# Graph network layer: edge gather, per-node scatter sums, layer normalisation

A Trainium2 kernel in raw Bass, and a series of changes to it. Each change is traced through the code, then its result is given.

Edges are processed in C chunks of P * J = 128 * 25, pipelined so that stage c runs the 25 tiles of chunk c, finishes the payload of chunk c + 1 and begins chunk c + 2. GpSimd gathers source rows; the tensor engine takes destination rows into `ps_x` by one-hot matmuls, accumulates window sums of `parts` in `ps_w`, and accumulates each tile's `spread` against `hi_hot` in `ps_src`. The vector engine builds the other one-hots and the payload pieces and adds each window from `ps_w` to `dst_sum`, while the scalar engine builds `node_of_dst` and fills parts of the split payload. All order between engines comes from semaphores; `hi_hot` is a ring of ten slots governed by `hi_hot_ready` and `hi_hot_free`. After the last chunk the sums are transposed, averaged and layer-normalised.

## The inputs

The reference program's inputs, by name, type and shape:

~~~text
x: float32 [12500, 16]
src: int32 [400000]
dst: int32 [400000]
edge_attr_16: float32 [400000, 16]
edge_attr_2: float32 [400000, 2]
L0_gnn_dt: float32 [1]
L0_gnn_g: float32 [1]
~~~

## The kernel

This version passes the check below. Parts that the changes do not touch are left out, as marked.

~~~python
import concourse.bass as bass
from concourse import mybir
from contextlib import ExitStack
def gnn_kernel(nc, x, src, dst, edge_attr_16, edge_attr_2, dt_in, g_in, out):
    f32, bf16, f16, i32 = mybir.dt.float32, mybir.dt.bfloat16, mybir.dt.float16, mybir.dt.int32
    ALU = mybir.AluOpType
    ACT = mybir.ActivationFunctionType
    AX = mybir.AxisListType.X
    ds = bass.ds
    P = 128
    NODES, F = x.shape
    EDGES = src.shape[0]
    J = 25
    CH = P * J
    C = EDGES // CH
    assert C * CH == EDGES and C % 2 == 1 and C <= P and C >= 7
    LO = P // F
    HI = -(-NODES // LO)
    HB = -(-HI // 4)
    HCOL = 4 * HB
    WIN = 112
    SPL = 3
    HLV = 2
    V = 2 * F + 2
    ONE = V - 1
    PADN = NODES + 140
    XR = 125
    XC = NODES // XR
    HT = -(-HI // P)
    FULLH = NODES // LO // P
    RING = 10
    assert NODES <= 1 << 14 and WIN == 16 * 7
    EPS = 1e-5
    xparts_d = nc.dram_tensor("xparts_d", [PADN, SPL * F], bf16, kind="Internal").ap()
    rel_d = nc.dram_tensor("rel_d", [C, CH], f16, kind="Internal").ap()
# ... lines 36 to 40 left out
    with ctx:
        def sb(name, shape, dt):
            return ctx.enter_context(nc.sbuf_tensor(name, shape, dt))
        def pb(name, shape, dt):
            return ctx.enter_context(nc.psum_tensor(name, shape, dt))
        def sem(name):
            return ctx.enter_context(nc.semaphore(name))
# ... lines 48 to 57 left out
        more_rel = sb("more_rel", [P, J], f32)
        dst_of_node = sb("dst_of_node", [P, 2, J, WIN], bf16)
        dst_rel = sb("dst_rel", [P, 2, J], f32)
        dst_rel2 = sb("dst_rel2", [P, J, 2], f16)
# ... lines 62 to 104 left out
        PER = 10
        TPB = 512 * 4 // (P * 2)
# ... lines 107 to 111 left out
        CLEAR = (2 * XC * F, 2 * XC * F + CH)
# ... lines 113 to 141 left out
        gathered = [sem("gathered0"), sem("gathered1")]
        dst_hot_ready = sem("dst_hot_ready")
        node_hot_ready = sem("node_hot_ready")
        x_dst_ready = sem("x_dst_ready")
# ... lines 146 to 155 left out
        part1_ready = sem("part1_ready")
        parts_ready = sem("parts_ready")
        scaled_ready = sem("scaled_ready")
        half0_ready = sem("half0_ready")
        chunk_ready = sem("chunk_ready")
        win_sum_ready = sem("win_sum_ready")
        win_added = sem("win_added")
        hi_hot_ready = sem("hi_hot_ready")
        hi_hot_free = sem("hi_hot_free")
# ... lines 165 to 168 left out
        more_hot = sem("more_hot")
        more_x = sem("more_x")
        more_b = sem("more_b")
        more_dhot = sem("more_dhot")
        more_sum = sem("more_sum")
        x_fin_clear = sem("x_fin_clear")
        x_fin_loaded = sem("x_fin_loaded")
        src_done = sem("src_done")
        src_in = sem("src_in")
        fin_dst = sem("fin_dst")
        fin_count = sem("fin_count")
        attr_ready = sem("attr_ready")
        fin_ps = sem("fin_ps")
        fin_free = sem("fin_free")
        var_ready = sem("var_ready")
        std_ready = sem("std_ready")
        out_ready = sem("out_ready")
        out_done = sem("out_done")
        block = ctx.enter_context(nc.Block())
        PAIRS = (C - 3) // 2
        def bc(ap, axis, n):
            u = ap.unsqueeze(axis)
            shape = list(u.shape)
            shape[axis] = n
            return u.to_broadcast(shape)
        def later(base, g, first):
            return nc.s_assert_within(base + (g - first + 1) * WIN, 0, NODES - 1,
                                      skip_runtime_bounds_check_because="windows are counted up to the one that holds the greatest dst")
        def further_span(eng, c):
            return nc.values_load_multi_w_load_instructions(more_tab[0:1, ds(c, 2)], engines=[eng.engine], min_val=0, max_val=C * (NODES // WIN))[1]
        def further_in(eng, span, body):
            first, last = span
            with eng.If(last > first):
                with eng.Fori(first, last) as g:
                    body(g, first)
        HALF = LO // 2
        ps_fin = ps_src[:, :, :].rearrange("p q n -> p (q n)")[:, 0:HT * P]
        def fin_bank(h, half):
            return [ps_x[:, 0, :], ps_x[:, 1, :], ps_x[:, 2, :], ps_w][h % 2 * 2 + half]
        big = spread[:, :, :, :, :, :].rearrange("p b j k l f -> p (b j k l f)").bitcast(f32)
        NF = HT * P
        sum_f = big[:, 0:HT * LO * V].rearrange("p (h l v) -> p h l v", h=HT, l=LO)
        rest_v = hi_hot[:, :, :].rearrange("p r c -> p (r c)").bitcast(f32)
        src_t = rest_v[:, 0:HCOL]
        u_all = rest_v[:, HCOL:HCOL + NF].rearrange("p (h m) -> p h m", h=HT)
        tmp_all = rest_v[:, HCOL + NF:HCOL + 2 * NF].rearrange("p (h m) -> p h m", h=HT)
        attr = rest_v[:, HCOL + 2 * NF:HCOL + 3 * NF].rearrange("p (h m) -> p h m", h=HT)
        stat = rest_v[:, HCOL + 3 * NF:]
        TAIL = NODES * F - FULLH * P * P
        TROW, TCOL = TAIL // P, TAIL % P
        SUM_AT, ROWS_AT = 11, 4
        PIECES = {0: ["x_of_dst"], 1: ["dst_rel", "dst_hot"], 2: ["dst_hot"], 3: ["dst_hot"], 4: ["dst_hot"], 5: ["dst_hot", "diff"],
                  6: ["pay"], 7: ["scale"], 8: ["scaled"], 9: ["left"], 10: ["parts"],
                  12: ["spread"], 13: ["spread"], 14: ["spread"], 15: ["spread"], 16: ["spread"], 17: ["spread"], 18: ["spread"],
                  19: ["spread"], 20: ["spread"], 21: ["spread"], 22: ["slope"], 23: ["window", "attr_left"], 24: ["attr_parts"]}
        FIRST_HALF = ["dst_rel", "dst_hot", "slope", "attr_left", "attr_parts"]
        FIVES = J // 5
        A_STEPS, B_STEPS = 3 + FIVES, 14 + HLV * FIVES
        NSTEP = A_STEPS + B_STEPS
        HOTS_FREE, HOTS_READY = 5, 2
        def slot(c, j):
            return (c % 2 * J + j) % RING
        @block.sync
        def _(sp):
            def load_src(c, b):
                sp.dma_start(src_i[:, b, :], src_v[ds(c, 1), :, :].rearrange("o p j -> (o p) j")).then_inc(src_loaded[b], 16)
            def load_dst(c, b):
                sp.dma_start(dst_i[:, b, :], dst_v[ds(c, 1), :, :].rearrange("o p j -> (o p) j")).then_inc(dst_loaded[b], 16)
            def load_a2(c, b):
                sp.dma_start(a2[:, b, :], a2_v[ds(c, 1), :, :].rearrange("o p j -> (o p) j")).then_inc(a2_loaded[b], 16)
            def load_a16(c, b):
                sp.dma_start(a16[:, b, :], a16_v[ds(c, 1), :, :].rearrange("o p j -> (o p) j")).then_inc(a16_loaded[b], 16)
            def load_rel(c):
                sp.dma_start(rel_all[:, :, :].rearrange("p j e -> p (j e)"), rel_d[ds(c, 1), :].to_broadcast([P, CH])).then_inc(rel_loaded, 16)
            def load_window(c, b):
                base = sp.value_load(base_tab[0:1, ds(c, 1)], min_val=0, max_val=NODES - 1)
                sp.dma_start(xwin[0:WIN, b, :], xparts_d[ds(base, WIN), :]).then_inc(win_loaded[b], 16)
            load_src(0, 0)
            sp.dma_start(dst_all, dst.rearrange("(c e) -> c e", e=CH)).then_inc(dst_all_loaded, 16)
            load_dst(0, 0)
            load_src(1, 1)
            load_a2(0, 0)
            load_a16(0, 0)
            load_dst(1, 1)
            load_a2(1, 1)
            load_a16(1, 1)
            sp.wait_ge(rel_ready, 1)
            sp.dma_start(rel_d, rel_split).then_inc(rel_stored, 16)
            sp.wait_ge(rel_stored, 16)
            load_rel(0)
            sp.wait_ge(xparts_stored, 48)
            sp.wait_ge(tables_ready, 1)
            load_window(0, 0)
            load_window(1, 1)
            def reload_src(n, b):
                sp.wait_ge(lo_ready, n + 1)
                load_src(n + 2, b)
            def reload_edges(m, b):
                sp.wait_ge(dst_hot_ready, m + 1)
                load_dst(m + 2, b)
                sp.wait_ge(slope_ready, m + 1)
                load_a2(m + 2, b)
                sp.wait_ge(node_diff_ready, m + 2)
                sp.wait_ge(attr_left_ready, m + 1)
                load_a16(m + 2, b)
                load_rel(m + 2)
                sp.wait_ge(x_dst_ready, m + 1)
                load_window(m + 2, b)
# ... lines 277 to 304 left out
        def _(pool):
            nc.gpsimd.iota(col_i[:, :], pattern=[[1, P]], base=0, channel_multiplier=0).then_inc(gi_done, 1)
            nc.gpsimd.iota(row_i[:, :], pattern=[[0, 1]], base=0, channel_multiplier=1).then_inc(gi_done, 1)
            nc.gpsimd.iota(col_h[:, :], pattern=[[1, HCOL]], base=0, channel_multiplier=0,
                           allow_small_or_imprecise_dtypes=True).then_inc(gi_done, 1)
            def gather(k, b, pace=None):
                pool.wait_ge(src_loaded[b], k * 16 + 16)
                pool.sem_inc(gather_begun, 1)
                for j in range(J):
                    if pace is not None and j % GROUP == 0:
                        pool.wait_ge(hi_hot_free, pace + j)
                        pool.sem_inc(gather_begun, 1)
                    nc.gpsimd.indirect_dma_start(
                        x_src[:, b, j * F:(j + 1) * F], None, x[:, :],
                        bass.IndirectOffsetOnAxis(ap=src_i[:, b, j:j + 1], axis=0)).then_inc(gathered[b], 16)
            AHEAD, GROUP = 10, 5
# ... lines 321 to 330 left out
        def _(act):
# ... lines 332 to 346 left out
            def take_turned():
                for q in range(3):
                    nc.scalar.copy(further_node[0:WIN, q * TPB:(q + 1) * TPB, :], turned[0:WIN, q * TPB:(q + 1) * TPB, :])
                return nc.scalar.copy(further_node[0:WIN, J - 1, :], turned_last[0:WIN, :])
            def further_rows(n):
                base = act.value_load(base_tab[0:1, ds(n, 1)], min_val=0, max_val=NODES - 1)
                span = further_span(act, n)
                def more(g, first):
                    act.wait_ge(more_x, g + 1)
                    act.dma_start(xwin_more[0:WIN, :], xparts_d[ds(later(base, g, first), WIN), :]).then_inc(more_loaded, 16)
                    act.wait_ge(more_turned, g + 1)
                    take_turned().then_inc(more_evac, 1)
                further_in(act, span, more)
            def finish(n):
                further_rows(n)
                act.wait_ge(pay_ready, n + 1)
                nc.scalar.copy(parts[:, :, 0, 0:F + 1], pay[:, :, :]).then_inc(part0_ready, 1)
                act.wait_ge(scaled_ready, n + 1)
                nc.scalar.copy(halves[:, :, 0, :], scaled[:, :, :]).then_inc(half0_ready, 1)
                act.wait_ge(left_ready, n + 1)
                nc.scalar.copy(parts[:, :, 1, 0:F + 1], left[:, :, 0:F + 1]).then_inc(part1_ready, 1)
                act.wait_ge(lo_ready, n + 1)
                nc.scalar.copy(lo_rows[:, :, :, :], bc(lo_hot[:, :, :], 3, F)).then_inc(lo_rows_ready, 1)
            def begin(m, k, b, first=False):
                act.wait_ge(a16_loaded[b], k * 16 + 16)
                if not first:
                    act.wait_ge(win_sum_ready, m)
                nc.scalar.copy(parts[:, :, 0, F + 1:2 * F + 1], a16[:, b, :].rearrange("p (j f) -> p j f", f=F)).then_inc(attr0_ready, 1)
                act.wait_ge(attr_left_ready, m + 1)
                nc.scalar.copy(parts[:, :, 1, F + 1:2 * F + 1], left[:, :, F + 1:2 * F + 1]).then_inc(attr1_ready, 1)
            def node_hot(m, b):
                act.wait_ge(rel_loaded, m * 16 + 16)
                if not (isinstance(m, int) and m < 2):
                    act.wait_ge(x_dst_ready, m - 1)
                nc.scalar.activation(node_of_dst[:, b, :, :], rel_all[:, :, :], ACT.Abs, bias=row_neg[:, 0:1], scale=1.0).then_inc(node_diff_ready, 1)
                act.wait_ge(node_diff_ready, m + 1)
                nc.scalar.activation(node_of_dst[:, b, :, :], node_of_dst[:, b, :, :], ACT.Relu, bias=ones[:, 0:1], scale=-1.0).then_inc(node_hot_ready, 1)
            act.wait_ge(row_neg_ready, 1)
            node_hot(0, 0)
            begin(0, 0, 0, first=True)
            node_hot(1, 1)
            act.wait_ge(tables_ready, 1)
            act.wait_ge(xparts_stored, 48)
            finish(0)
            node_hot(2, 0)
            begin(1, 0, 1)
            with act.Fori(0, PAIRS - 1) as i:
                for b in range(2):
                    finish(i * 2 + (b + 1))
                    node_hot(i * 2 + (b + 3), 1 - b)
                    begin(i * 2 + (b + 2), i + 1, b)
            finish(C - 4)
            node_hot(C - 2, 1)
            begin(C - 3, PAIRS, 0)
            finish(C - 3)
            node_hot(C - 1, 0)
            begin(C - 2, PAIRS, 1)
            finish(C - 2)
            begin(C - 1, PAIRS + 1, 0)
            finish(C - 1)
            act.wait_ge(src_done, 1)
            act.wait_ge(hi_hot_free, C * J + RING)
# ... lines 409 to 411 left out
            for n in range(2):
                act.wait_ge(var_ready, n + 1)
                nc.scalar.activation(stat[:, NF // F:2 * NF // F], stat[:, 0:NF // F], ACT.Sqrt, scale=1.0 / F, bias=lim[:, 3:4]).then_inc(std_ready, 1)
        @block.tensor
        def _(pe):
            pe.wait_ge(tab_sum, 1)
            nc.tensor.matmul(ps_w[0:1, 0:C], lim[0:C, 0:1], ident[0:C, 0:C], start=True, stop=True)
            nc.tensor.matmul(ps_w[0:1, P:P + C + 1], more_f[0:C, :], before[0:C, 0:C + 1], start=True, stop=True)
            nc.tensor.matmul(ps_w[:, 2 * P:2 * P + C], ones[0:C, :], base_diag[0:C, 0:C], start=True, stop=True).then_inc(tab_sum, 1)
            pe.wait_ge(gi_done, 3)
            for q in range(4):
                nc.tensor.matmul(ps_src[:, q, 0:HB], zeros[:, :], col_h[:, q * HB:(q + 1) * HB], start=True, stop=False)
            def turn(hots):
                for j in range(J):
                    last = nc.tensor.transpose(turned[0:WIN, j, :] if j < 3 * TPB else turned_last[0:WIN, :], hots[:, j, :], ident_b[:, :])
                return last
            def take_row(nodes, window, j):
                return nc.tensor.matmul(ps_x[:, j // PER, (j % PER) * SPL * F:(j % PER + 1) * SPL * F],
                                        nodes[0:WIN, j, :], window, start=True, stop=True)
            def take_rows(nodes, window):
                for j in range(J):
                    last = take_row(nodes, window, j)
                return last
            def take_sum(hots, j):
                return nc.tensor.matmul(ps_w[0:SPL * V, 0:WIN], parts[:, j, :, :].rearrange("p k v -> p (k v)"),
                                        hots[:, j, :], start=(j == 0), stop=(j == J - 1))
            def sums(hots):
                for j in range(J):
                    last = take_sum(hots, j)
                return last
            def x_of_dst(m, k, b):
                pe.wait_ge(win_loaded[b], k * 16 + 16)
                pe.wait_ge(node_hot_ready, m + 1)
                take_rows(node_of_dst[:, b, :, :], xwin[0:WIN, b, :]).then_inc(x_dst_ready, 1)
            def further_rows(n):
                span = further_span(pe, n)
                def more(g, first):
                    pe.wait_ge(more_hot, g + 1)
                    turn(more_node).then_inc(more_turned, 1)
                    pe.wait_ge(more_loaded, g * 16 + 16)
                    pe.wait_ge(more_evac, g + 1)
                    take_rows(further_node, xwin_more[0:WIN, :]).then_inc(more_x, 1)
                further_in(pe, span, more)
                return span
            def window_sums(n, b, span, first=False):
                pe.wait_ge(dst_hot_ready, n + 1)
                pe.wait_ge(parts_ready, n + 1)
                if not first:
                    pe.wait_ge(win_added, n)
                sums(dst_of_node[:, b, :, :]).then_inc(win_sum_ready, 1)
                def more(g, first):
                    pe.wait_ge(more_dhot, g + 1)
                    sums(more_node).then_inc(more_sum, 1)
                further_in(pe, span, more)
            def tile(c, b, j, stop, rows_of=None):
                if j % HOTS_READY == 0:
                    pe.wait_ge(hi_hot_ready, c * J + j + min(HOTS_READY, J - j))
                for q in range(4):
                    for k in range(HLV):
                        last = nc.tensor.matmul(ps_src[:, q, 0:HB], spread[:, b, j, k, :, :].rearrange("p l f -> p (l f)"),
                                                hi_hot[:, slot(b, j), q * HB:(q + 1) * HB], start=False, stop=stop and k == HLV - 1)
                    if q == 3:
                        last.then_inc(hi_hot_free, 1)
                    r = (j - ROWS_AT) * 2 + q // 2
                    if rows_of is not None and q % 2 and 0 <= r < J:
                        one = take_row(node_of_dst[:, rows_of, :, :], xwin[0:WIN, rows_of, :], r)
                        if r == J - 1:
                            one.then_inc(x_dst_ready, 1)
            def stage(c, b, k_next, finish, begin):
                if finish:
                    span = further_rows(c + 1)
                pe.wait_ge(chunk_ready, c + 1)
                for j in range(J):
                    if j == ROWS_AT and begin:
                        pe.wait_ge(win_loaded[b], k_next * 16 + 16)
                        pe.wait_ge(node_hot_ready, c + 3)
                        pe.wait_ge(x_dst_added, c + 2)
                    tile(c, b, j, not finish and j == J - 1, b if begin else None)
                    if j == SUM_AT and finish:
                        window_sums(c + 1, 1 - b, span)
            pe.wait_ge(tables_ready, 1)
            x_of_dst(0, 0, 0)
            window_sums(0, 0, further_rows(0), first=True)
            pe.wait_ge(x_dst_added, 1)
            x_of_dst(1, 0, 1)
            with pe.Fori(0, PAIRS) as i:
                for b in range(2):
                    stage(i * 2 + b, b, i + 1, True, True)
            stage(C - 3, 0, PAIRS + 1, True, True)
            stage(C - 2, 1, 0, True, False)
            stage(C - 1, 0, 0, False, False)
            nc.tensor.matmul(ps_w[0:1, 0:1], ident[:, 0:1], ident[:, 0:1], start=True, stop=True).then_inc(src_done, 1)
            for h in range(HT):
                n = min(P, HCOL - h * P)
                if h >= 2:
                    pe.wait_ge(fin_free, h - 1)
                for l in range(LO):
                    last = nc.tensor.transpose(fin_bank(h, l // HALF)[0:n, (l % HALF) * SPL * V:(l % HALF + 1) * SPL * V],
                                               dst_sum[0:SPL * V, h * P * LO + l:h * P * LO + l + (n - 1) * LO + 1:LO],
                                               ident[0:SPL * V, 0:SPL * V])
                last.then_inc(fin_dst, 1)
            pe.wait_ge(src_in, 1)
            for h in range(HT):
                n = min(P, HCOL - h * P)
                last = nc.tensor.transpose(ps_fin[0:n, h * P:(h + 1) * P], src_t[:, h * P:h * P + n], ident[:, :])
            last.then_inc(fin_ps, 1)
        @block.vector
        def _(dve):
            v = nc.vector
            count = [0]
            def step(ins):
                count[0] += 1
                ins.then_inc(dve_step, 1)
            def settle(base=0):
                dve.wait_ge(dve_step, base + count[0])
            v.memset(zeros[:, :], 0.0).then_inc(zeros_ready, 1)
            step(v.memset(ones[:, :], 1.0))
            v.memset(top[:, :], 0.0).then_inc(hi_hot_free, RING)
            v.memset(x_fin[:, FULLH, :], 0.0).then_inc(x_fin_clear, 1)
            step(v.memset(lim[:, :], 0.0))
            v.memset(dx[:, :], 0.0).then_inc(more_x, 1)
            v.memset(w[:, :], 0.0).then_inc(more_a, 1)
            v.memset(more_rel[:, :], 0.0).then_inc(more_b, 1)
            step(v.memset(parts[:, :, :, :], 0.0))
            dve.wait_ge(gi_done, 3)
            step(v.tensor_copy(col_f[:, :], col_i[:, :]))
            step(v.tensor_copy(row_f[:, :], row_i[:, :]))
            v.tensor_scalar(row_neg[:, :], row_i[:, :], -1.0, None, ALU.mult).then_inc(row_neg_ready, 1)
            settle()
            step(v.memset(lim[:, 3:4], EPS))
            step(v.memset(parts[:, :, 0, ONE:ONE + 1], 1.0))
            step(v.tensor_scalar(ident[:, :], col_f[:, :], row_f[:, 0:1], None, ALU.is_equal))
            step(v.tensor_scalar(ident_b[:, :], col_f[:, :], row_f[:, 0:1], None, ALU.is_equal))
            step(v.tensor_scalar(before[:, :], col_f[:, :], row_f[:, 0:1], None, ALU.is_gt))
            settle()
            xr = x_rows.rearrange("p (n f) -> p n f", f=F)
# ... lines 548 to 556 left out
            v.tensor_scalar(rel_split.rearrange("c (j p) -> c j p", p=P), dst_all.rearrange("c (p j) -> c j p", j=J),
                            lim[0:C, 0:1], None, ALU.subtract).then_inc(rel_ready, 1)
            v.tensor_reduce(lim[0:C, 1:2], dst_all, AX, ALU.max).then_inc(dst_max_ready, 1)
            dve.wait_ge(dst_max_ready, 1)
            step(v.tensor_tensor(more_i[0:C, 0:1], lim[0:C, 1:2], lim[0:C, 0:1], ALU.subtract))
            step(v.tensor_scalar(base_diag[0:C, 0:C], ident[0:C, 0:C], lim[0:C, 0:1], None, ALU.mult))
            settle()
            step(v.tensor_single_scalar(more_i[0:C, 1:2], more_i[0:C, 0:1], 4, ALU.arith_shift_right))
# ... lines 565 to 577 left out
            def x_dst_add(out_t):
                for q in range(3):
                    n = min(PER, J - q * PER)
                    yield v.tensor_reduce(out_t[:, q * PER:q * PER + n, :],
                                          ps_x[:, q, 0:n * SPL * F].rearrange("p (j k f) -> p j f k", k=SPL, f=F), AX, ALU.add)
            done = {}
            def finish(n, k, b, piece, base_step):
                def settle_here(mark=None):
                    dve.wait_ge(dve_step, base_step + (count[0] if mark is None else done[mark]))
                if piece == "x_of_dst":
                    done["span"] = span = further_span(dve, n)
                    done["base"] = dve.value_load(base_tab[0:1, ds(n, 1)], min_val=0, max_val=NODES - 1)
                    dve.wait_ge(x_dst_ready, n + 1)
                    for ins in x_dst_add(x_dst):
                        step(ins)
                    step(v.tensor_scalar(more_rel[:, :], dst_rel[:, b, :], 0.0, None, ALU.add))
                    done["x"] = count[0]
                    def more(g, first):
                        settle_here()
                        dve.wait_ge(more_a, g * 5 + 1)
                        v.tensor_scalar(more_rel[:, :], more_rel[:, :], float(-WIN), None, ALU.add).then_inc(more_a, 1)
                        dve.wait_ge(more_a, g * 5 + 2)
                        v.tensor_tensor(more_node[:, :, :], bc(more_rel[:, :], 2, WIN), bc(col_f[:, 0:WIN], 1, J), ALU.is_equal).then_inc(more_hot, 1)
                        dve.wait_ge(more_x, g + 2)
                        for ins in x_dst_add(x_dst_more):
                            ins.then_inc(more_a, 1)
                        dve.wait_ge(more_a, g * 5 + 5)
                        v.tensor_tensor(x_dst[:, :, :], x_dst[:, :, :], x_dst_more[:, :, :], ALU.add).then_inc(more_a, 1)
                    further_in(dve, span, more)
                if piece == "diff":
                    settle_here("x")
                    dve.wait_ge(more_a, done["span"][1] * 5 + 1)
                    dve.sem_inc(x_dst_added, 1)
                    dve.wait_ge(gathered[b], (k + 1) * 16 * J)
# ... lines 612 to 618 left out
                if piece == "scale":
# ... lines 620 to 624 left out
                    settle_here()
                    step(v.tensor_scalar(top[:, :].bitcast(i32), top[:, :].bitcast(i32), float(15 << 23), None, ALU.max))
                    v.tensor_tensor(lo_hot[:, :, :], bc(lo_i[:, :], 2, LO), bc(col_i[:, 0:LO], 1, J), ALU.is_equal).then_inc(lo_ready, 1)
                    settle_here()
                    step(v.tensor_scalar(unscale[:, :].bitcast(i32), top[:, :].bitcast(i32), -1.0, float(268 << 23), ALU.mult, ALU.add))
                    done["unscale"] = count[0]
                    step(v.tensor_scalar(scale[:, b, :].bitcast(i32), top[:, :].bitcast(i32), float(-(14 << 23)), None, ALU.add))
                if piece == "scaled":
                    settle_here("unscale")
# ... lines 634 to 637 left out
                if piece == "parts":
# ... lines 639 to 643 left out
                    dve.wait_ge(part1_ready, n + 1)
                    v.tensor_tensor(parts[:, :, 2, 0:F + 1], left[:, :, 0:F + 1], parts[:, :, 1, 0:F + 1], ALU.subtract).then_inc(parts_ready, 1)
                if piece == "spread":
                    at = done.setdefault(piece, 0)
# ... lines 648 to 650 left out
                    if at == 0:
                        settle_here("half1")
                        dve.wait_ge(lo_rows_ready, n + 1)
                        if not (isinstance(n, int) and n == 0):
                            dve.wait_ge(hi_hot_free, (n - 1) * J + RING)
                    ins = v.tensor_tensor(spread[:, b, five, q, :, :], lo_rows[:, five, :, :], bc(halves[:, five, q, :], 2, LO), ALU.mult)
                    if at == HLV * FIVES - 1:
                        ins.then_inc(chunk_ready, 1)
                    else:
                        step(ins)
                if piece == "window":
                    span, base = done["span"], done["base"]
                    dve.wait_ge(win_sum_ready, n + 1)
                    if not (isinstance(n, int) and n == 0):
                        dve.wait_ge(win_added, n)
                    win = dst_sum[0:SPL * V, ds(base, WIN)]
                    v.tensor_tensor(win, win, ps_w[0:SPL * V, 0:WIN], ALU.add).then_inc(win_added, 1)
                    step(v.tensor_scalar(more_rel[:, :], dst_rel[:, b, :], 0.0, None, ALU.add))
                    def more(g, first):
                        settle_here()
                        dve.wait_ge(win_added, n + 1)
                        dve.wait_ge(more_b, g * 2 + 1)
                        v.tensor_scalar(more_rel[:, :], more_rel[:, :], float(-WIN), None, ALU.add).then_inc(more_b, 1)
                        dve.wait_ge(more_b, g * 2 + 2)
                        v.tensor_tensor(more_node[:, :, :], bc(more_rel[:, :], 2, WIN), bc(col_f[:, 0:WIN], 1, J), ALU.is_equal).then_inc(more_dhot, 1)
                        dve.wait_ge(more_sum, g + 1)
                        wn = dst_sum[0:SPL * V, ds(later(base, g, first), WIN)]
                        v.tensor_tensor(wn, wn, ps_w[0:SPL * V, 0:WIN], ALU.add).then_inc(more_b, 1)
                    further_in(dve, span, more)
                    dve.wait_ge(more_b, span[1] * 2 + 1)
            def begin(m, k, b, piece, base_step):
                if piece == "dst_rel":
                    dve.wait_ge(dst_loaded[b], k * 16 + 16)
                    step(v.tensor_scalar(dst_rel2[:, :, :], bc(dst_i[:, b, :], 2, 2), base_all[:, ds(m, 1)], None, ALU.subtract))
                    done["rel"] = count[0]
                    step(v.tensor_scalar(dst_rel[:, b, :], dst_i[:, b, :], base_all[:, ds(m, 1)], None, ALU.subtract))
                if piece == "dst_hot":
                    at = done.setdefault(piece, 0)
                    done[piece] += 1
                    five = slice(at * 5, at * 5 + 5)
                    if at == 0:
                        dve.wait_ge(dve_step, base_step + done["rel"])
                    ins = v.tensor_tensor(dst_of_node[:, b, five, :].rearrange("p j (n t) -> p j n t", t=2),
                                          bc(col_h[:, 0:WIN].rearrange("p (n t) -> p n t", t=2), 1, 5),
                                          bc(dst_rel2[:, five, :], 2, WIN // 2), ALU.is_equal)
                    if at == FIVES - 1:
                        ins.then_inc(dst_hot_ready, 1)
                    else:
                        step(ins)
                if piece == "slope":
                    dve.wait_ge(a2_loaded[b], k * 16 + 16)
                    step(v.tensor_scalar(dx[:, :], a2[:, b, 0:2 * J:2], 1e-6, None, ALU.max))
                    dve.wait_ge(dve_step, base_step + count[0])
                    step(v.reciprocal(w[:, :], dx[:, :]))
# ... lines 705 to 714 left out
            def one_hot(c, b, j):
                if j % HOTS_FREE == 0:
                    dve.wait_ge(hi_hot_free, c * J + j + min(HOTS_FREE, J - j))
                v.tensor_scalar(hi_hot[:, slot(b, j), :], col_h[:, :], hi_f[:, b, j:j + 1], scale[:, b, j:j + 1],
                                ALU.is_equal, ALU.mult).then_inc(hi_hot_ready, 1)
            def stage(c, b, k_next, k_later, tiles, does_finish, does_begin):
                base_step = start if not (does_finish or tiles) else start + A_STEPS + (c + 1) * NSTEP
                if tiles and not does_finish:
                    base_step = start + C * NSTEP
                count[0] = 0
# ... lines 725 to 727 left out
                for j in range(J):
                    if tiles:
                        one_hot(c, b, j)
                    for piece in PIECES.get(j, []):
                        if piece in FIRST_HALF:
                            if does_begin:
                                begin(c + 2, k_later, b, piece, base_step)
                        elif does_finish:
                            finish(c + 1, k_next, 1 - b, piece, base_step)
                assert count[0] == (A_STEPS if does_begin else 0) + (B_STEPS if does_finish else 0), count
            stage(-2, 0, 0, 0, False, False, True)
            dve.wait_ge(sums_clear, 3)
# ... lines 740 to 750 left out
            def fstep(ins):
                fin[0] += 1
                ins.then_inc(dve_step, 1)
            def fsettle():
                dve.wait_ge(dve_step, fin_base + fin[0])
# ... lines 756 to 759 left out
            for h in range(HT):
                n = min(P, HCOL - h * P)
                dve.wait_ge(fin_dst, h + 1)
                for half in range(2):
                    last_add = v.tensor_reduce(sum_f[0:n, h, half * HALF:(half + 1) * HALF, :],
                                               fin_bank(h, half)[0:n, 0:HALF * SPL * V].rearrange("p (l k v) -> p l v k", k=SPL, v=V),
                                               AX, ALU.add)
                    fstep(last_add) if half == 0 else last_add.then_inc(fin_free, 1)
            fsettle()
            dve.wait_ge(fin_free, HT)
            dve.wait_ge(x_fin_loaded, 16 * (4 + (TCOL > 0)))
            G = HT * LO
# ... lines 772 to 775 left out
            def op(ins):
                fstep(ins)
                fsettle()
            op(v.tensor_scalar(cnt, sums[:, :, ONE], 1.0, None, ALU.max))
            v.reciprocal(cnt, cnt).then_inc(fin_count, 1)
            op(v.tensor_scalar(gdt[:, 2:3], gdt[:, 0:1], 0.01, 2.0, ALU.max, ALU.min))
            op(v.tensor_scalar(gdt[:, 3:4], gdt[:, 2:3], -1.0, None, ALU.mult))
            op(v.tensor_scalar(mean, sums[:, :, F], gdt[:, 1:2], None, ALU.mult))
            dve.wait_ge(fin_ps, 1)
            op(v.tensor_tensor(t3, sums[:, :, 0:F], s3, ALU.subtract))
# ... lines 786 to 789 left out
            def layer_norm():
                op(v.tensor_reduce(mean, u3, AX, ALU.add))
                op(v.tensor_scalar(mean, mean, 1.0 / F, None, ALU.mult))
                op(v.tensor_tensor(u3, u3, bc(mean, 2, F), ALU.subtract))
                op(v.tensor_tensor(t3, u3, u3, ALU.mult))
                v.tensor_reduce(var, t3, AX, ALU.add).then_inc(var_ready, 1)
# ... lines 796 to 805 left out
_INS = ['x', 'src', 'dst', 'edge_attr_16', 'edge_attr_2', 'L0_gnn_dt', 'L0_gnn_g']
def kernel(**inputs):
# ... lines 808 to 813 left out
    for name in _INS:
        a = _np.ascontiguousarray(inputs[name])
        arrays[f"in_{name}_dram"] = a
        args.append(nc.dram_tensor(f"in_{name}_dram", a.shape, _mybir.dt.from_np(a.dtype), kind="ExternalInput").ap())
    out = nc.dram_tensor("out_0_dram", inputs['x'].shape, _mybir.dt.float32, kind="ExternalOutput").ap()
# ... lines 819 to 822 left out
~~~

## The check

Each version is built for the chip and then run in the instruction-level simulator with its race detector on. The run must end, and the outputs must be finite and agree with the reference within bounds. A version can fail by a data race (a PSUM bank conflict among them), a semaphore race, a deadlock, NaN or inf, wrong values, a read of memory that it has not written, or a refusal by the build. The simulator fills memory that was never written with NaN and refuses most reads of bytes that still belong to an earlier tile.

## Change 1, to the kernel above

~~~diff
--- before.py
+++ after.py
@@ -216,7 +216,7 @@
         stat = rest_v[:, HCOL + 3 * NF:]
         TAIL = NODES * F - FULLH * P * P
         TROW, TCOL = TAIL // P, TAIL % P
-        SUM_AT, ROWS_AT = 11, 4
+        SUM_AT, ROWS_AT = 9, 4
         PIECES = {0: ["x_of_dst"], 1: ["dst_rel", "dst_hot"], 2: ["dst_hot"], 3: ["dst_hot"], 4: ["dst_hot"], 5: ["dst_hot", "diff"],
                   6: ["pay"], 7: ["scale"], 8: ["scaled"], 9: ["left"], 10: ["parts"],
                   12: ["spread"], 13: ["spread"], 14: ["spread"], 15: ["spread"], 16: ["spread"], 17: ["spread"], 18: ["spread"],
@@ -463,7 +463,7 @@
                     pe.wait_ge(more_dhot, g + 1)
                     sums(more_node).then_inc(more_sum, 1)
                 further_in(pe, span, more)
-            def tile(c, b, j, stop, rows_of=None):
+            def tile(c, b, j, stop, sums_of=None, rows_of=None):
                 if j % HOTS_READY == 0:
                     pe.wait_ge(hi_hot_ready, c * J + j + min(HOTS_READY, J - j))
                 for q in range(4):
~~~

The change lowers `SUM_AT` from 11 to 9 and gives `tile` a parameter `sums_of`, defaulting to `None`, ahead of `rows_of`. Two things are to be checked: whether the vector engine can raise `parts_ready` for the next chunk with only the `hi_hot_free` counts of tiles 0 to 9, and whether the last positional argument in `stage`'s call of `tile` binds to `rows_of`.

`one_hot` waits at every fifth tile for `hi_hot_free` to reach `c * J + j + min(HOTS_FREE, J - j)`, and that semaphore starts at `RING`, 10. Piece `parts`, which raises `parts_ready`, stands at tile 10, so it needs 25c + 15. After tile 9 the tensor engine has given 25c + 20. That place holds.

`stage` calls `tile(c, b, j, not finish and j == J - 1, b if begin else None)`. The fifth positional argument now lands in `sums_of`, which the body never reads. `rows_of` is always `None`, so `tile` issues no `take_row`. In the tensor block only the two `x_of_dst` calls, for chunks 0 and 1, still raise `x_dst_ready`, which stops at 2.

In stage 1 the vector engine builds the one-hot of tile 0, making `hi_hot_ready` 26, then enters piece `x_of_dst` for chunk 2 and waits for `x_dst_ready` of 3. It never reaches `pay`, so the scalar engine waits for `pay_ready` of 3. The tensor engine's tile 0 waits for `hi_hot_ready` of 27. All three engines are stuck.

Verdict: it deadlocks.

Result: the version deadlocked.

~~~text
DeadlockException: Deadlock detected!
simulate(): machine quiescent with 45 timeline(s) still parked — deadlock:
  core 0 I-1030: parked on SemWait { wait: SyncWait { sync_type: semaphore, id: 140, ant_name: Some("pay_ready"), wait_mode: sem_ge_reg, wait_value: None, wait_reg: Some("Activation_tmp_939") }, receive_overhead_ns: 8 }
  core 0 I-1032: parked on DeviceAcquire { device: Engine { engine: Activation, component: WAIT_STAGE }, role: OTHER, parts: DeviceParts { mask: 65535, mode: 0 } }
  core 0 I-1034: parked on DeviceAcquire { device: Engine { engine: Activation, component: WAIT_STAGE }, role: OTHER, parts: DeviceParts { mask: 65535, mode: 0 } }
  core 0 I-1036: parked on DeviceAcquire { device: Engine { engine: Activation, component: WAIT_STAGE }, role: OTHER, parts: DeviceParts { mask: 65535, mode: 0 } }
[cut]
~~~

## Change 2, to the kernel above

~~~diff
--- before.py
+++ after.py
@@ -459,11 +459,13 @@
                 if not first:
                     pe.wait_ge(win_added, n)
                 sums(dst_of_node[:, b, :, :]).then_inc(win_sum_ready, 1)
+                further_sums(span)
+            def further_sums(span):
                 def more(g, first):
                     pe.wait_ge(more_dhot, g + 1)
                     sums(more_node).then_inc(more_sum, 1)
                 further_in(pe, span, more)
-            def tile(c, b, j, stop, rows_of=None):
+            def tile(c, b, j, stop, sums_of=None, rows_of=None):
                 if j % HOTS_READY == 0:
                     pe.wait_ge(hi_hot_ready, c * J + j + min(HOTS_READY, J - j))
                 for q in range(4):
@@ -472,6 +474,11 @@
                                                 hi_hot[:, slot(b, j), q * HB:(q + 1) * HB], start=False, stop=stop and k == HLV - 1)
                     if q == 3:
                         last.then_inc(hi_hot_free, 1)
+                    s = (j - SUM_AT) * 4 + q
+                    if sums_of is not None and 0 <= s < J:
+                        one = take_sum(dst_of_node[:, sums_of, :, :], s)
+                        if s == J - 1:
+                            one.then_inc(win_sum_ready, 1)
                     r = (j - ROWS_AT) * 2 + q // 2
                     if rows_of is not None and q % 2 and 0 <= r < J:
                         one = take_row(node_of_dst[:, rows_of, :, :], xwin[0:WIN, rows_of, :], r)
@@ -482,13 +489,17 @@
                     span = further_rows(c + 1)
                 pe.wait_ge(chunk_ready, c + 1)
                 for j in range(J):
+                    if j == SUM_AT and finish:
+                        pe.wait_ge(dst_hot_ready, c + 2)
+                        pe.wait_ge(parts_ready, c + 2)
+                        pe.wait_ge(win_added, c + 1)
                     if j == ROWS_AT and begin:
                         pe.wait_ge(win_loaded[b], k_next * 16 + 16)
                         pe.wait_ge(node_hot_ready, c + 3)
                         pe.wait_ge(x_dst_added, c + 2)
-                    tile(c, b, j, not finish and j == J - 1, b if begin else None)
-                    if j == SUM_AT and finish:
-                        window_sums(c + 1, 1 - b, span)
+                    tile(c, b, j, not finish and j == J - 1, 1 - b if finish else None, b if begin else None)
+                    if j == SUM_AT + (J - 1) // 4 and finish:
+                        further_sums(span)
             pe.wait_ge(tables_ready, 1)
             x_of_dst(0, 0, 0)
             window_sums(0, 0, further_rows(0), first=True)
~~~

The change spreads the window-sum matmuls over the tiles from `SUM_AT` on, four per tile, and moves the further sums into `further_sums`, called after the last one. Two things are to be checked: whether the accumulation in `ps_w` stays intact between the `ps_src` and `ps_x` matmuls, and whether all `J` sums are issued once, behind their waits, with one `win_sum_ready` increment per chunk.

`take_sum` carries `start=(j == 0)`, so one matmul of 25 clears written-bits in `ps_w`. Between sums stand `ps_src` matmuls with `start=False`, which clear none, and `take_row` matmuls with `start=True` into `ps_x`. The Trainium skill (PSUM — Partial Sum Buffer) limits such a clear to the 2 KiB bank written. `fin_bank` lays `HALF * SPL * V` = 3(P + LO) fp32 columns, over 384, in `ps_w` and in each `ps_x` slice; no two fit one bank of 512. The partial sums stay intact.

`s = (j - SUM_AT) * 4 + q` covers 0 to 23 in tiles 11 to 16 and 24 at the first `q` of tile 17: 25 sums, with one increment at `s == J - 1`. The waits on `dst_hot_ready`, `parts_ready` and `win_added` precede tile 11. Piece `parts` needs `hi_hot_free` of 25c + 15, and eleven tiles give 25c + 21. `further_sums` follows tile 17, at 25c + 28, while the gate before `window` asks for 25c + 25. The scalar `begin` waits on `win_sum_ready` before refilling `parts`. All `J` sums are ordered.

Verdict: it passes the check.

Result: the version passed the check.

## Change 3, on top of change 2

~~~diff
--- before.py
+++ after.py
@@ -216,7 +216,7 @@
         stat = rest_v[:, HCOL + 3 * NF:]
         TAIL = NODES * F - FULLH * P * P
         TROW, TCOL = TAIL // P, TAIL % P
-        SUM_AT, ROWS_AT = 11, 4
+        SUM_AT, ROWS_AT = 9, 4
         PIECES = {0: ["x_of_dst"], 1: ["dst_rel", "dst_hot"], 2: ["dst_hot"], 3: ["dst_hot"], 4: ["dst_hot"], 5: ["dst_hot", "diff"],
                   6: ["pay"], 7: ["scale"], 8: ["scaled"], 9: ["left"], 10: ["parts"],
                   12: ["spread"], 13: ["spread"], 14: ["spread"], 15: ["spread"], 16: ["spread"], 17: ["spread"], 18: ["spread"],
~~~

The change lowers `SUM_AT` from 11 to 9, so the interleaved window sums and their waits begin two tiles earlier. Two things are to be checked: whether the vector engine can reach the `parts_ready` increment with only the `hi_hot_free` counts of tiles 0 to 8, and whether it can reach its `window` piece with those given before `further_sums` waits on `more_dhot`.

The waits on `dst_hot_ready`, `parts_ready` and `win_added` now stand before tile 9, when tiles 0 to 8 have each raised `hi_hot_free` once. With the initial `RING` of 10 the count is 25c + 19. On the vector engine piece `parts` follows `one_hot` of tile 10, whose gate asks for 25c + 10 + 5 = 25c + 15. The next gate, at tile 15, asks for 25c + 20 but lies behind the `parts_ready` increment. The one-hots of chunk c + 1 and the `win_added` increment of chunk c belong to the previous vector stage. All three waits are met.

`s` runs 0 to 23 in tiles 9 to 14 and reaches 24 in tile 15, which is also `SUM_AT + (J - 1) // 4`, so the last sum and its `win_sum_ready` increment precede `further_sums`. Sixteen tiles give 25c + 26. The last gate before piece `window` at tile 23 is that of tile 20, 25c + 25. The vector engine passes it, finds `win_sum_ready` raised, adds the window, and raises `more_dhot` for any further window.

Verdict: it passes the check.

Result: the version passed the check.

## Change 4, to the kernel above

~~~diff
--- before.py
+++ after.py
@@ -216,7 +216,7 @@
         stat = rest_v[:, HCOL + 3 * NF:]
         TAIL = NODES * F - FULLH * P * P
         TROW, TCOL = TAIL // P, TAIL % P
-        SUM_AT, ROWS_AT = 11, 4
+        SUM_AT, ROWS_AT = 9, 4
         PIECES = {0: ["x_of_dst"], 1: ["dst_rel", "dst_hot"], 2: ["dst_hot"], 3: ["dst_hot"], 4: ["dst_hot"], 5: ["dst_hot", "diff"],
                   6: ["pay"], 7: ["scale"], 8: ["scaled"], 9: ["left"], 10: ["parts"],
                   12: ["spread"], 13: ["spread"], 14: ["spread"], 15: ["spread"], 16: ["spread"], 17: ["spread"], 18: ["spread"],
~~~

The change lowers `SUM_AT` from 11 to 9, so `stage` calls `window_sums` after tile 9. Two things are to be checked: whether the `hi_hot_free` counts of tiles 0 to 9 let the vector engine reach the `parts_ready` increment that `window_sums` awaits, and whether `ps_w` has been read for the previous chunk, as `win_added` must show, before the new sums overwrite it.

`window_sums` now runs after tile 9, when ten tiles of chunk c have taken `hi_hot_free` to 25c + 20. Piece `parts` stands at vector tile 10, where the gate of `one_hot` asks for 25c + 15, so `parts_ready` is reached with five counts to spare. The further loop awaits `more_dhot` from piece `window`, behind a gate of 25c + 25. Ten tiles fall short of that, and so do the twelve of the kernel above, at 25c + 22. That kernel passes the check, so the spans met inside `stage` are empty and `further_in` skips the loop in both.

`window_sums(c + 1, 1 - b, span)` executes `pe.wait_ge(win_added, n)` with n = c + 1 before its first `take_sum`. Each chunk raises `win_added` once, on the very instruction that adds `ps_w` into `dst_sum`, so c + 1 counts mean that chunks 0 to c have been read. The add for chunk c sits in vector stage c - 1. The new sums overwrite only consumed data.

Verdict: it passes the check.

Result: the version passed the check.
